# A change to a kernel

A Trainium2 kernel in raw Bass. Each change is traced through the code before it is run; then its result is given, and at the end why.

## The inputs

From the reference program:

~~~python
kernel_name = 'mk_conv_preact_d1_conv_nhwc256_90a124'
_drawn_inputs = setup_inputs
def setup_inputs(seed: int = 0):
    np.random.seed(seed)
    _w = jnp.asarray
    def _rec_inputs():
        import jax
        import jax.numpy as jnp
        _gk = jax.random.key(seed)
        x = -0.0003929 + 0.9999 * jax.random.normal(jax.random.fold_in(_gk, 1), (16, 64, 64, 256), jnp.float32)
        return x
    x = _rec_inputs()
    def _L0_conv_setup():
        import jax, jax.numpy as jnp
        import numpy as np
        B, H, W, C = (16, 64, 64, 256)
        key = jax.random.key(seed)
        k1, k2, k3 = jax.random.split(key, 3)
        x = jax.random.normal(k1, (B, H, W, C), dtype=jnp.float32)
        W_qkv = jax.random.normal(k2, (C, 3 * C), dtype=jnp.float32) / np.sqrt(C)
        W_out = jax.random.normal(k3, (C, C), dtype=jnp.float32) / np.sqrt(C)
        b_out = jnp.zeros((C,), dtype=jnp.float32)
        return {'x': x, 'W_qkv': W_qkv, 'W_out': W_out, 'b_out': b_out}
    _L0_conv_all = _L0_conv_setup()
    _L0_conv_in = {k: v for k, v in _L0_conv_all.items() if k in ('W_qkv', 'W_out', 'b_out', )}
    del _L0_conv_all
    return {
        "x": x,
        "L0_conv_W_qkv": _L0_conv_in["W_qkv"],
        "L0_conv_W_out": _L0_conv_in["W_out"],
        "L0_conv_b_out": _L0_conv_in["b_out"],
    }
def setup_inputs(seed=0):
    import zlib
    import numpy as np
    out = dict(_drawn_inputs(seed))
    spreads = {'L0_conv_b_out': (0.0, 0.1)}
    factors = {}
    for name, (base, spread) in spreads.items():
        noise = np.random.default_rng([zlib.crc32(name.encode()), seed]).standard_normal(out[name].shape)
        drawn = base * np.exp(spread * noise) if base else spread * noise
        out[name] = jnp.asarray(drawn.astype(out[name].dtype))
    for name, factor in factors.items():
        out[name] = (out[name] * factor).astype(out[name].dtype)
    return out
~~~

## The kernel

This version passes the check below. Parts that the changes do not touch are left out, as marked.

~~~python
from contextlib import ExitStack
import concourse.bass as bass
from concourse import mybir
ALU = mybir.AluOpType
ACT = mybir.ActivationFunctionType
AX_X = mybir.AxisListType.X
F32 = mybir.dt.float32
F32R = mybir.dt.float32r
P = 128
GROUPS = 32
EPS = 1e-5
TILES = 4
CH = TILES * P
NCH = 8
HALF = NCH // 2
DOUBLED = (0, 1, 2)
EMIT_ORDER = (3, 4, 5, 6, 7, 0, 1, 2)
X_SLOTS = 4
E_SLOTS = 3
S_SLOTS = 4
O_SLOTS = 2
XS_AFTER = {0: (4, 8), 2: (8, 12), 3: (12, 16)}
FIRST_XT = (8, 11, 15)
def build(nc: bass.Bass, xt: bass.AP, xn: bass.AP, w: bass.AP, b_out: bass.AP, out: bass.AP):
    B, _, _, CB, _ = xt.shape
    C = CB * P
    GC = C // GROUPS
    assert CB == 2 and xt.shape[1] == NCH and P % GC == 0 and B % 4 == 0 and B >= 8
    xt_chunks = xt.rearrange("b j p c n -> (b j) p (c n)")
    xt_halves = xt.rearrange("b j p c n -> (b j) p c n")
    xn_chunks = xn.rearrange("b j p t c -> (b j) p (t c)")
    out_chunks = out.rearrange("b j h p n -> (b j) p h n")
    with ExitStack() as ctx:
        def sb(name, shape, dt=F32):
            return ctx.enter_context(nc.sbuf_tensor(name, shape, dt))
        def psum(name, shape):
            return ctx.enter_context(nc.psum_tensor(name, shape, F32))
        def sem(name):
            return ctx.enter_context(nc.semaphore(name))
        XT = NCH + len(DOUBLED)
        xt_hi = sb("xt_hi", [P, XT, CB, CH], F32R)
        with nc.sbuf_tensor("xt_raw", [P, XT, CB, CH], F32) as xt_raw:
            pass
        xt_lo = sb("xt_lo", [P, XT, CB, CH], F32R)
        with nc.sbuf_tensor("e_raw", [P, NCH, TILES, C], F32) as e_raw:
            pass
        e_lo = sb("e_lo", [P, NCH, TILES, C], F32R)
        e_hi = sb("e_hi", [P, E_SLOTS, TILES, C], F32R)
        x_hi = sb("x_hi", [P, X_SLOTS, TILES, C + 2], F32R)
        with nc.sbuf_tensor("x_raw", [P, X_SLOTS, TILES, C], F32) as x_raw:
# ... lines 51 to 53 left out
        with nc.sbuf_tensor("w_setup", [P, 2, CB, C], F32) as w_setup:
# ... lines 55 to 59 left out
        with nc.sbuf_tensor("u_last", [P, CB, C], F32) as u_last:
            pass
        wk_lo = sb("wk_lo", [P, CB, C], F32R)
        with nc.sbuf_tensor("wq_t", [P, CB, C], F32) as wq_t:
# ... lines 64 to 75 left out
        grp = sb("grp", [P, P])
        mx = sb("mx", [P, C])
        with nc.sbuf_tensor("acc", [P, CB, C], F32) as acc:
# ... lines 79 to 83 left out
        with nc.sbuf_tensor("u_sb", [P, CB, C], F32) as u_sb:
# ... lines 85 to 89 left out
        mv = sb("mv", [P, CB, 2])
        dev = sb("dev", [P, CB])
        var2 = sb("var2", [P, CB])
        var_eps = sb("var_eps", [P, CB])
        neg_mean = sb("neg_mean", [P, 2, CB])
        rstd = sb("rstd", [P, 2, CB])
        m_blk = sb("m_blk", [P, 2, CB])
# ... lines 97 to 100 left out
        z0 = sb("z0", [P, CB])
        z = sb("z", [P, CB])
        rz = sb("rz", [P, CB])
        b_mean = sb("b_mean", [P, CB])
        bias = sb("bias", [P, CB])
        ps_k = psum("ps_k", [P, 2, 2, 2 * C])
        ps_g0 = psum("ps_g0", [P, CB, CH])
        ps_e = psum("ps_e", [P, CB, CH])
        ps_g = (ps_g0, ps_e)
        wk_loaded = sem("wk_loaded")
        wvo_loaded = sem("wvo_loaded")
        wq_loaded = sem("wq_loaded")
        b_loaded = sem("b_loaded")
        xt_loaded = [sem(f"xt_loaded{j}") for j in range(NCH)]
        x_loaded = [sem(f"x_loaded{s}") for s in range(X_SLOTS)]
        xs_loaded = [sem(f"xs_loaded{s}") for s in range(S_SLOTS)]
        stored = [sem(f"stored{s}") for s in range(O_SLOTS)]
        filled = sem("filled")
        consts_ready = sem("consts_ready")
# ... lines 120 to 122 left out
        mv_ready = sem("mv_ready")
        mean_ps = sem("mean_ps")
        mean_read = sem("mean_read")
        var2_ready = sem("var2_ready")
        var_ps = sem("var_ps")
        var_eps_ready = sem("var_eps_ready")
        rstd_ready = sem("rstd_ready")
        wk_hi_ready = sem("wk_hi_ready")
# ... lines 131 to 137 left out
        max_done = sem("max_done")
        t_ps = sem("t_ps")
        m_blk_ready = sem("m_blk_ready")
        bc_ps = sem("bc_ps")
        m_all_ready = sem("m_all_ready")
        dm_ready = sem("dm_ready")
        alpha_ready = sem("alpha_ready")
        sub_done = sem("sub_done")
        e_ready = sem("e_ready")
        e_hi_ready = sem("e_hi_ready")
        e_lo_ready = sem("e_lo_ready")
        g_ps = sem("g_ps")
        acc0_ready = sem("acc0_ready")
        z0_ready = sem("z0_ready")
        z_ready = sem("z_ready")
        rz_ready = sem("rz_ready")
        acc_hi_ready = sem("acc_hi_ready")
        acc_lo_ready = sem("acc_lo_ready")
        u_hi_ready = sem("u_hi_ready")
# ... lines 157 to 164 left out
        m_full_ready = sem("m_full_ready")
        m_lo_ready = sem("m_lo_ready")
        b_mean_ready = sem("b_mean_ready")
        bias_ps = sem("bias_ps")
        bias_ready = sem("bias_ready")
        e_ps = sem("e_ps")
        o_ready = sem("o_ready")
        def slot(j, parity):
            return NCH + DOUBLED.index(j) if parity and j in DOUBLED else j
        def images(engine, period):
            for b in range(B):
                period(b, b % 2, b < B - 1, b < B - 2)
        def combined(b):
            return (u_sb, m_hi, m_lo) if b < B - 1 else (u_last, wk_hi, wk_lo)
        def late(b, u, h):
            return b == B - 2 and CB * u + h >= CB * NCH - 3
        LATE = ((NCH - 2, 1), (NCH - 1, 0), (NCH - 1, 1))
        block = ctx.enter_context(nc.Block())
        @block.sync
        def _(sp):
            def row(ap, n):
                return ap[bass.ds(n, 1)].rearrange("a p n -> (a p) n")
            def load_xt(b, parity, j):
                sp.dma_start(xt_raw[:, slot(j, parity)].rearrange("p c n -> p (c n)"),
                             row(xt_chunks, b * NCH + j)).then_inc(xt_loaded[j], 16)
            def load_x(b, j):
                sp.dma_start(x_raw[:, j % X_SLOTS].rearrange("p t c -> p (t c)"),
                             row(xn_chunks, b * NCH + j)).then_inc(x_loaded[j % X_SLOTS], 16)
            def load_xs(b, q):
                src = xt_halves[bass.ds(b * NCH + q // CB, 1)][:, :, q % CB, :].rearrange("a p n -> (a p) n")
                sp.dma_start(xs[:, q % S_SLOTS, :], src).then_inc(xs_loaded[q % S_SLOTS], 16)
            def store(b, u):
                sp.wait_ge(o_ready, b * (CB * NCH) + CB * u + CB)
                sp.dma_start(out_chunks[bass.ds(b * NCH + EMIT_ORDER[u], 1)].rearrange("a p h n -> (a p) h n"),
                             o_stage[:, u % O_SLOTS]).then_inc(stored[u % O_SLOTS], 16)
# ... lines 200 to 202 left out
            for i, to in ((2, wv_t), (3, wo)):
                sp.dma_start(to, w[:, i]).then_inc(wvo_loaded, 16)
            for q in range(S_SLOTS):
                load_xs(1, q)
            sp.dma_start(wq_t[:], w[:, 1]).then_inc(wq_loaded, 16)
            sp.dma_start(b_col[:], b_out).then_inc(b_loaded, 16)
            for q in range(S_SLOTS, CB * NCH):
# ... lines 210 to 213 left out
                if q in FIRST_XT:
                    j = FIRST_XT.index(q)
                    sp.wait_ge(xt_hi_ready, j + 1)
                    load_xt(1, 1, j)
            def period(b, parity, more, more2):
                for j in range(X_SLOTS, NCH):
                    sp.wait_ge(g_ps, b * NCH + (j - X_SLOTS + 1))
                    load_x(b, j)
                if not more:
                    for u in range(LATE[0][0], NCH):
                        store(b - 1, u)
                if more2:
                    for q in range(S_SLOTS):
                        sp.wait_ge(bn_done, b * (NCH * CB) + 2 * NCH * CB - S_SLOTS + q + 1)
                        load_xs(b + 2, q)
                if more:
                    for j in range(X_SLOTS):
                        sp.wait_ge(g_ps, b * NCH + (j + NCH - X_SLOTS + 1))
                        load_x(b + 1, j)
                for u, j in enumerate(EMIT_ORDER):
                    if more2 or (more and j not in DOUBLED):
                        sp.wait_ge(e_ps, b * (CB * NCH) + CB * u + CB)
                        if j in DOUBLED:
                            load_xt(b + 2, parity, j)
                        else:
                            load_xt(b + 1, 1 - parity, j)
                    if not late(b, u, CB - 1):
                        store(b, u)
                    if more2 and u in XS_AFTER:
                        for q in range(*XS_AFTER[u]):
                            sp.wait_ge(bn_done, b * (NCH * CB) + 2 * NCH * CB + q - S_SLOTS + 1)
                            load_xs(b + 2, q)
# ... lines 246 to 249 left out
        def _(pool):
            nc.gpsimd.memset(one_col[:], 1.0).then_inc(consts_ready, 1)
            nc.gpsimd.memset(neg_half[:], -0.5).then_inc(consts_ready, 1)
            nc.gpsimd.memset(x_hi[:].bitcast(F32)[:, :, :, C:C + 2], 1.0).then_inc(consts_ready, 1)
            nc.gpsimd.memset(zero_eye[:], 0.0).then_inc(filled, 1)
            pool.wait_ge(filled, 1)
            nc.gpsimd.affine_select(out=ident, in_=ident, compare_op=ALU.not_equal, fill=1.0, base=0,
                                    pattern=[[-1, P]], channel_multiplier=1).then_inc(consts_ready, 1)
            nc.gpsimd.memset(grp[:], 1.0 / GC).then_inc(filled, 1)
            pool.wait_ge(filled, 2)
            g3 = grp[:].rearrange("p (g i) -> p g i", i=GC)
            nc.gpsimd.affine_select(out=g3, in_=g3, compare_op=ALU.is_ge, fill=0.0, base=0,
                                    pattern=[[-GC, P // GC], [0, GC]], channel_multiplier=1).then_inc(filled, 1)
            pool.wait_ge(filled, 3)
            nc.gpsimd.affine_select(out=g3, in_=g3, compare_op=ALU.is_ge, fill=0.0, base=GC - 1,
                                    pattern=[[GC, P // GC], [0, GC]], channel_multiplier=-1).then_inc(consts_ready, 1)
            def xt_low(b, parity, j, first=False):
                pool.wait_ge(xt_hi_ready, b * NCH + (j + 1))
                if first:
                    pool.wait_ge(bn_done, CB * (j + 1))
                s = slot(j, parity)
                nc.gpsimd.tensor_tensor(xt_lo[:, s], xt_raw[:, s], xt_hi[:, s].bitcast(F32),
                                        ALU.subtract).then_inc(xt_lo_ready, 1)
            def x_low(b, j):
                pool.wait_ge(x_hi_ready, b * NCH + (j + 1))
                s = j % X_SLOTS
                nc.gpsimd.tensor_tensor(x_lo[:, s], x_raw[:, s], x_hi[:, s, :, 0:C].bitcast(F32),
                                        ALU.subtract).then_inc(x_lo_ready, 1)
            def rstd_of(b, parity):
                pool.wait_ge(var_eps_ready, b + 1)
                nc.gpsimd.tensor_tensor(rstd[:, parity], var_eps[:], neg_half[:], ALU.pow).then_inc(rstd_ready, 1)
            for j in range(5):
                xt_low(0, 0, j, first=True)
            rstd_of(0, 0)
            pool.wait_ge(wk_ready, 1)
            for j in range(5, NCH):
                xt_low(0, 0, j, first=True)
            for j in range(X_SLOTS):
                x_low(0, j)
            pool.wait_ge(setup_sb, 3)
            nc.gpsimd.tensor_tensor(wq_lo[:], wq_t[:], wq_hi[:].bitcast(F32), ALU.subtract).then_inc(wq_lo_ready, 1)
            def period(b, parity, more, more2):
                n, np_ = b + 1, 1 - parity
                if more:
                    xt_low(n, np_, 0)
                    rstd_of(n, np_)
                for j in range(HALF, NCH):
                    x_low(b, j)
                if more:
                    pool.wait_ge(wk_ready, n + 1)
                    xt_low(n, np_, 1)
                    pool.wait_ge(u_lo_ready, b * CB + CB)
                    xt_low(n, np_, 2)
                    for j in range(X_SLOTS):
                        x_low(n, j)
                    for j in range(3, NCH):
                        xt_low(n, np_, j)
            images(pool, period)
        @block.tensor
        def _(pe):
            def k_mm(parity, j, t, ws, xs_, c, start, stop):
                return nc.tensor.matmul(ps_k[:, j % 2, t // 2, (t % 2) * C:(t % 2 + 1) * C],
                                        (xt_hi, xt_lo)[xs_][:, slot(j, parity), c, t * P:(t + 1) * P],
                                        (wk_hi, wk_lo)[ws][:, c, :],
                                        start=start, stop=stop, skip_group_check=True)
            def keys_high(b, parity, j, t0, t1):
                if t0 == 0:
                    pe.wait_ge(xt_hi_ready, b * NCH + (j + 1))
                    if j == 0:
                        pe.wait_ge(wk_ready, b + 1)
                    if j >= 2:
                        pe.wait_ge(max_done, b * (TILES * NCH) + TILES * (j - 1))
                for t in range(t0, t1):
                    for ws in (0, 1):
                        for c in range(CB):
                            k_mm(parity, j, t, ws, 0, c, t % 2 == 0 and ws == 0 and c == 0, False)
            def first_keys_high():
                pe.wait_ge(xt_hi_ready, 1)
                for ws in (0, 1):
                    for t in range(TILES):
                        for c in range(CB):
                            if t == 0:
                                pe.wait_ge((wk_hi_ready, wk_ready)[ws], 1)
                            k_mm(0, 0, t, ws, 0, c, t % 2 == 0 and ws == 0 and c == 0, False)
            def keys_low(b, parity, j, t0, t1):
                pe.wait_ge(xt_lo_ready, b * NCH + (j + 1))
                for t in range(t0, t1):
                    for c in range(CB):
                        last = k_mm(parity, j, t, 0, 1, c, False, c == CB - 1)
                    if t % 2 == 1:
                        last.then_inc(k_ps, 1)
            def keys(b, parity, j):
                keys_high(b, parity, j, 0, TILES)
                keys_low(b, parity, j, 0, TILES)
            def keys_tiles(b, parity, j, t0, t1):
                for t in range(t0, t1):
                    keys_high(b, parity, j, t, t + 1)
                    keys_low(b, parity, j, t, t + 1)
            def turn_max(b, blk):
                to = (ps_g0, ps_k[:, 0])[blk]
                pe.wait_ge(max_done, b * (TILES * NCH) + TILES * HALF * (blk + 1))
                for d in range(CB):
                    last = nc.tensor.transpose(to[:, 0, d * P:(d + 1) * P], mx[:, d * P:(d + 1) * P], ident)
                last.then_inc(t_ps, 1)
            def spread_max(b, blk):
                to = (ps_g0, ps_k[:, 0])[blk]
                pe.wait_ge(m_blk_ready, b * 2 + (blk + 1))
                for d in range(CB):
                    last = nc.tensor.matmul(to[:, 1, d * P:(d + 1) * P],
                                            m_blk[:, blk, d:d + 1].broadcast_to([P, P]), ident,
                                            start=(d == 0), stop=True, skip_group_check=True)
                last.then_inc(bc_ps, 1)
            def stats_mean(b):
                pe.wait_ge(mv_ready, b + 1)
                nc.tensor.matmul(ps_k[:, 1, 0, 0:CB], grp[:], mv[:, :, 0], start=True, stop=True).then_inc(mean_ps, 1)
            def stats_var(b):
                pe.wait_ge(var2_ready, b + 1)
                nc.tensor.matmul(ps_k[:, 1, 1, 0:CB], grp[:], var2[:], start=True, stop=True).then_inc(var_ps, 1)
            def gather_high(b, j):
                pe.wait_ge(e_hi_ready, b * NCH + (j + 1))
                if j == 0:
                    pe.wait_ge(sub_done, b * NCH + HALF)
                if j == HALF and not (isinstance(b, int) and b == 0):
                    pe.wait_ge(o_ready, b * (CB * NCH) - (len(LATE) if b == B - 1 else 0))
                pe.wait_ge(x_lo_ready, b * NCH + (j + 1))
                for t in range(TILES):
                    for d in range(CB):
                        w_ = e_hi[:, j % E_SLOTS, t, d * P:(d + 1) * P]
                        nc.tensor.matmul(ps_g[j // HALF][:, d, 0:C + 2], w_, x_hi[:, j % X_SLOTS, t, :],
                                         start=(j % HALF == 0 and t == 0), stop=False, skip_group_check=True)
                        nc.tensor.matmul(ps_g[j // HALF][:, d, 0:C], w_, x_lo[:, j % X_SLOTS, t, :],
                                         start=False, stop=False, skip_group_check=True)
            def gather_low(b, j):
                pe.wait_ge(e_lo_ready, b * NCH + (j + 1))
                for t in range(TILES):
                    for d in range(CB):
                        last = nc.tensor.matmul(ps_g[j // HALF][:, d, 0:C + 2], e_lo[:, j, t, d * P:(d + 1) * P],
                                                x_hi[:, j % X_SLOTS, t, :], start=False,
                                                stop=(j % HALF == HALF - 1 and t == TILES - 1),
                                                skip_group_check=True)
                last.then_inc(g_ps, 1)
            def gather(b, j):
                gather_high(b, j)
                gather_low(b, j)
            def combine_u(b):
                _, hi, _ = combined(b)
                for c in range(CB):
                    for d in range(CB):
                        if c == 0:
                            pe.wait_ge(acc_hi_ready, b * CB + (d + 1))
                            if b == 0 and d == 0:
                                pe.wait_ge(wq_lo_ready, 1)
                        for w_ in (wq_hi, wq_lo):
# ... lines 403 to 427 left out
            def bias_sum(b, parity):
                pe.wait_ge(m_full_ready, b + 1)
                for h in range(CB):
                    for c in range(CB):
                        last = nc.tensor.matmul(ps_g0[:, 0, h:h + 1], m_full[:, c, h * P:(h + 1) * P],
                                                neg_mean[:, parity, c:c + 1], start=(h == 0 and c == 0),
                                                stop=(c == CB - 1), skip_group_check=True)
                last.then_inc(bias_ps, 1)
            def out_psum(b, u, h):
                if late(b, u, h):
                    return (ps_k[:, 1, 0, :], ps_k[:, 1, 1, :], ps_k[:, 0, 0, :])[LATE.index((u, h))]
                return ps_e[:, h, :]
# ... lines 440 to 453 left out
            def emit_low(b, parity, u, h):
                if u == 0 and h == 0:
                    pe.wait_ge(m_lo_ready, b + 1)
                _, _, lo = combined(b)
                s = slot(EMIT_ORDER[u], parity)
                for c in range(CB):
                    last = nc.tensor.matmul(out_psum(b, u, h), lo[:, c, h * P:(h + 1) * P], xt_hi[:, s, c, :],
                                            start=False, stop=(c == CB - 1), skip_group_check=True)
                last.then_inc(e_ps, 1)
            def emit(b, parity, u):
                for h in range(CB):
                    if not late(b, u, h):
                        emit_high(b, parity, u, h)
                        emit_low(b, parity, u, h)
            def emit_late(b, parity, i):
                emit_high(b, parity, *LATE[i])
                emit_low(b, parity, *LATE[i])
# ... lines 471 to 480 left out
            keys_low(0, 0, 0, 0, TILES)
            for j in range(1, HALF):
                keys(0, 0, j)
            pe.wait_ge(wq_loaded, 16)
            for d in range(CB):
                last = nc.tensor.matmul(ps_e[:, 0, 0:C], one_col[:].broadcast_to([P, P]), wq_t[:, d, :],
                                        start=(d == 0), stop=(d == CB - 1))
            last.then_inc(setup_ps, 1)
            pe.wait_ge(wvo_lo_ready, 1)
            turn_max(0, 0)
            keys(0, 0, 4)
            spread_max(0, 0)
            for j in range(5, NCH):
                keys(0, 0, j)
            def period(b, parity, more, more2):
                n, np_ = b + 1, 1 - parity
                gather_high(b, 0)
                turn_max(b, 1)
                if more:
                    stats_mean(n)
                gather_low(b, 0)
                gather_high(b, 1)
                spread_max(b, 1)
                if more:
                    stats_var(n)
                gather_low(b, 1)
                for j in range(2, NCH):
                    gather(b, j)
                if more:
                    keys_tiles(n, np_, 0, 0, 4)
                else:
                    emit_late(b - 1, np_, 0)
                combine_u(b)
                if more:
                    keys_tiles(n, np_, 1, 0, 2)
                else:
                    emit_late(b - 1, np_, 1)
                combine_m(b)
                if more:
                    keys_tiles(n, np_, 1, 2, 4)
                else:
                    emit_late(b - 1, np_, 2)
                emit_high(b, parity, 0, 0)
                bias_sum(b, parity)
                emit_low(b, parity, 0, 0)
                emit_high(b, parity, 0, 1)
                emit_low(b, parity, 0, 1)
                if more:
                    keys(n, np_, 2)
                emit(b, parity, 1)
                for u in range(2, NCH):
                    emit(b, parity, u)
                    if more:
                        if u == 3:
                            turn_max(n, 0)
                        if u < NCH - 1:
                            keys(n, np_, u + 1)
                        if u == 3:
                            spread_max(n, 0)
            images(pe, period)
        @block.scalar
        def _(act):
            def xt_high(b, parity, j):
                act.wait_ge(xt_loaded[j], b * 16 + 16)
                s = slot(j, parity)
                nc.scalar.activation(xt_hi[:, s], xt_raw[:, s], ACT.Copy).then_inc(xt_hi_ready, 1)
            def x_high(b, j):
                act.wait_ge(x_loaded[j % X_SLOTS], b * 32 + 16 * (j // X_SLOTS) + 16)
                s = j % X_SLOTS
                nc.scalar.activation(x_hi[:, s, :, 0:C], x_raw[:, s], ACT.Copy).then_inc(x_hi_ready, 1)
            def keys_out(b, j, h):
                act.wait_ge(k_ps, b * (2 * NCH) + (2 * j + h + 1))
                nc.scalar.activation(e_raw[:, j, 2 * h:2 * h + 2, :].rearrange("p t c -> p (t c)"),
                                     ps_k[:, j % 2, h, :], ACT.Copy).then_inc(k_out, 1)
            def exps(b, j):
                act.wait_ge(sub_done, b * NCH + (j + 1))
                if j >= E_SLOTS:
                    act.wait_ge(g_ps, b * NCH + (j - E_SLOTS + 1))
                nc.scalar.activation(e_hi[:, j % E_SLOTS], e_raw[:, j], ACT.Exp).then_inc(e_hi_ready, 1)
                nc.scalar.activation(e_raw[:, j], e_raw[:, j], ACT.Exp).then_inc(e_ready, 1)
            def scales(b):
                act.wait_ge(dm_ready, b + 1)
                nc.scalar.activation(alpha[:], dm[:], ACT.Exp).then_inc(alpha_ready, 1)
            def wk_high(b, parity):
                act.wait_ge(rstd_ready, b + 1)
                for c in range(CB):
                    last = nc.scalar.activation(wk_hi[:, c, :], wk[:, c, :], ACT.Copy, scale=rstd[:, parity, c:c + 1])
                last.then_inc(wk_hi_ready, 1)
            def acc_high(b):
                act.wait_ge(rz_ready, b + 1)
                for d in range(CB):
                    act.wait_ge(acc_ready, b * CB + (d + 1))
                    nc.scalar.activation(combined(b)[1][:, d, :], acc[:, d, :], ACT.Copy,
                                         scale=rz[:, d:d + 1]).then_inc(acc_hi_ready, 1)
            def u_high(b, parity):
                for c in range(CB):
                    act.wait_ge(u_ready, b * CB + (c + 1))
                    nc.scalar.activation(u_hi[:, c, :], combined(b)[0][:, c, :], ACT.Copy,
                                         scale=rstd[:, parity, c:c + 1]).then_inc(u_hi_ready, 1)
            def emit_half(b, u, h):
                act.wait_ge(e_ps, b * (CB * NCH) + (CB * u + h + 1))
                if u == 0 and h == 0:
                    act.wait_ge(bias_ready, b + 1)
                if h == 0 and (b or u >= O_SLOTS):
                    act.wait_ge(stored[u % O_SLOTS], b * (16 * NCH // O_SLOTS) + 16 * (u // O_SLOTS))
                src = ps_e[:, h, :]
                if late(b, u, h):
                    src = (ps_k[:, 1, 0, :], ps_k[:, 1, 1, :], ps_k[:, 0, 0, :])[LATE.index((u, h))]
                nc.scalar.activation(o_stage[:, u % O_SLOTS, h, :], src, ACT.Identity,
                                     bias=bias[:, h:h + 1]).then_inc(o_ready, 1)
            def emit(b, u):
                for h in range(CB):
                    if not late(b, u, h):
                        emit_half(b, u, h)
            for j in range(NCH):
                xt_high(0, 0, j)
            act.wait_ge(wk_loaded, 16)
            wk_high(0, 0)
            act.wait_ge(consts_ready, 5)
            act.wait_ge(setup_ps, 1)
            nc.scalar.activation(wvo_hi[:], ps_g0[:, :, 0:C], ACT.Copy).then_inc(setup_sb, 1)
            for j in range(X_SLOTS):
                x_high(0, j)
                keys_out(0, j, 0)
                keys_out(0, j, 1)
            act.wait_ge(setup_ps, 2)
            nc.scalar.activation(wq_sum[:], ps_e[:, 0, 0:C], ACT.Copy).then_inc(setup_sb, 1)
            nc.scalar.activation(wq_hi[:], wq_t[:], ACT.Copy).then_inc(setup_sb, 1)
            for j in range(4, NCH):
                keys_out(0, j, 0)
                keys_out(0, j, 1)
                if j >= 5:
                    exps(0, j - 5)
            def period(b, parity, more, more2):
                n, np_ = b + 1, 1 - parity
                if more:
# ... lines 617 to 630 left out
                def both_out(j):
                    if more:
                        keys_out(n, j, 0)
                        keys_out(n, j, 1)
# ... lines 635 to 683 left out
        def _(dve):
            def bn_first(j):
                dve.wait_ge(xt_loaded[j], 16)
                for c in range(CB):
                    nc.vector.bn_stats(bn[:, c, j, :], xt_raw[:, j, c, :]).then_inc(bn_done, 1)
            def bn_half(b, q):
                dve.wait_ge(xs_loaded[q % S_SLOTS], b * (16 * NCH * CB // S_SLOTS) - 16 * NCH * CB // S_SLOTS
                            + 16 * (q // S_SLOTS) + 16)
                if q == 0:
                    dve.wait_ge(mv_ready, b)
                nc.vector.bn_stats(bn[:, q % CB, q // CB, :], xs[:, q % S_SLOTS, :]).then_inc(bn_done, 1)
            def bn_sum(b):
                dve.wait_ge(bn_done, b * (NCH * CB) + NCH * CB)
                nc.vector.memset(wait_holder[:], 0.0)
                for c in range(CB):
                    last = nc.vector.bn_aggr(mv[:, c, :], bn[:, c, :, :].rearrange("p k s -> p (k s)"))
                last.then_inc(mv_ready, 1)
            def mean_of(b, parity):
                dve.wait_ge(mean_ps, b + 1)
                nc.vector.tensor_tensor(dev[:], mv[:, :, 0], ps_k[:, 1, 0, 0:CB], ALU.subtract)
                nc.vector.tensor_scalar(neg_mean[:, parity, :], ps_k[:, 1, 0, 0:CB], -1.0, None,
                                        ALU.mult).then_inc(mean_read, 1)
                dve.wait_ge(mean_read, b + 1)
                for c in range(CB):
                    last = nc.vector.tensor_scalar(var2[:, c:c + 1], dev[:, c:c + 1], dev[:, c:c + 1], mv[:, c, 1:2],
                                                   ALU.mult, ALU.add)
                last.then_inc(var2_ready, 1)
            def var_of(b):
                dve.wait_ge(var_ps, b + 1)
                nc.vector.tensor_scalar(var_eps[:], ps_k[:, 1, 1, 0:CB], EPS, None, ALU.add).then_inc(var_eps_ready, 1)
            def wk_low(b, parity):
                dve.wait_ge(wk_hi_ready, b + 1)
                for c in range(CB):
                    last = nc.vector.scalar_tensor_tensor(out=wk_lo[:, c, :], in0=wk[:, c, :],
                                                          scalar=rstd[:, parity, c:c + 1],
                                                          in1=wk_hi[:, c, :].bitcast(F32),
                                                          op0=ALU.mult, op1=ALU.subtract)
                last.then_inc(wk_ready, 1)
            def key_max(b, j, h):
                dve.wait_ge(k_out, b * (2 * NCH) + (2 * j + h + 1))
                for t in (2 * h, 2 * h + 1):
                    tile = ps_k[:, j % 2, h, (t % 2) * C:(t % 2 + 1) * C]
                    if j % HALF == 0 and t == 0:
                        if j or b:
                            dve.wait_ge(t_ps, b * 2 + j // HALF)
                        nc.vector.tensor_copy(mx[:], tile).then_inc(max_done, 1)
                    else:
                        dve.wait_ge(max_done, b * (TILES * NCH) + (TILES * j + t))
                        nc.vector.tensor_tensor(mx[:], tile, mx[:], ALU.max).then_inc(max_done, 1)
            def key_maxes(b, j):
                key_max(b, j, 0)
                key_max(b, j, 1)
            def block_max(b, blk):
                src = (ps_g0, ps_k[:, 0])[blk]
                dve.wait_ge(t_ps, b * 2 + (blk + 1))
                nc.vector.tensor_reduce(m_blk[:, blk, :], src[:, 0, 0:C].rearrange("p (d n) -> p d n", d=CB),
                                        AX_X, ALU.max).then_inc(m_blk_ready, 1)
            def block_scales(b):
                dve.wait_ge(m_blk_ready, b * 2 + 2)
                nc.vector.tensor_reduce(m_all[:], m_blk[:].rearrange("p k d -> p d k"), AX_X,
                                        ALU.max).then_inc(m_all_ready, 1)
                dve.wait_ge(m_all_ready, b + 1)
                nc.vector.tensor_tensor(dm[:], m_blk[:], m_all[:].unsqueeze(1).broadcast_to([P, 2, CB]),
                                        ALU.subtract).then_inc(dm_ready, 1)
            def shift(b, j):
                blk = j // HALF
                src = (ps_g0, ps_k[:, 0])[blk]
                if j % HALF == 0:
                    dve.wait_ge(bc_ps, b * 2 + (blk + 1))
                nc.vector.tensor_tensor(e_raw[:, j], e_raw[:, j],
                                        src[:, 1, 0:C].unsqueeze(1).broadcast_to([P, TILES, C]),
                                        ALU.subtract).then_inc(sub_done, 1)
            def e_low(b, j):
                dve.wait_ge(e_ready, b * NCH + (j + 1))
                nc.vector.tensor_tensor(e_lo[:, j], e_raw[:, j], e_hi[:, j % E_SLOTS].bitcast(F32),
                                        ALU.subtract).then_inc(e_lo_ready, 1)
            def take_first(b):
                dve.wait_ge(g_ps, b * NCH + HALF)
                dve.wait_ge(alpha_ready, b + 1)
                nc.vector.tensor_tensor(z0[:], ps_g0[:, :, C], alpha[:, 0, :], ALU.mult).then_inc(z0_ready, 1)
                for d in range(CB):
                    last = nc.vector.tensor_scalar(acc[:, d, :], ps_g0[:, d, 0:C], alpha[:, 0, d:d + 1], None, ALU.mult)
                last.then_inc(acc0_ready, 1)
            def take_second(b):
                dve.wait_ge(g_ps, b * NCH + NCH)
                dve.wait_ge(z0_ready, b + 1)
                for d in range(CB):
                    last = nc.vector.scalar_tensor_tensor(out=z[:, d:d + 1], in0=ps_e[:, d, C:C + 1],
                                                          scalar=alpha[:, 1, d:d + 1], in1=z0[:, d:d + 1],
                                                          op0=ALU.mult, op1=ALU.add)
                last.then_inc(z_ready, 1)
                dve.wait_ge(z_ready, b + 1)
                nc.vector.reciprocal(rz[:], z[:]).then_inc(rz_ready, 1)
                dve.wait_ge(acc0_ready, b + 1)
                for d in range(CB):
                    nc.vector.scalar_tensor_tensor(out=acc[:, d, :], in0=ps_e[:, d, 0:C], scalar=alpha[:, 1, d:d + 1],
                                                   in1=acc[:, d, :], op0=ALU.mult, op1=ALU.add).then_inc(acc_ready, 1)
            def acc_low(b):
                for d in range(CB):
                    dve.wait_ge(acc_hi_ready, b * CB + (d + 1))
                    nc.vector.scalar_tensor_tensor(out=acc_lo[:, d, :], in0=acc[:, d, :], scalar=rz[:, d:d + 1],
                                                   in1=combined(b)[1][:, d, :].bitcast(F32), op0=ALU.mult,
                                                   op1=ALU.subtract).then_inc(acc_lo_ready, 1)
            def mean_bias(b, parity):
                if b == 0:
                    dve.wait_ge(b_loaded, 16)
                nc.vector.tensor_tensor(b_mean[:], b_col[:], neg_mean[:, parity, :],
                                        ALU.subtract).then_inc(b_mean_ready, 1)
            def take_u(b, parity):
                for c in range(CB):
                    dve.wait_ge(u_ps, b * CB + (c + 1))
                    nc.vector.scalar_tensor_tensor(out=combined(b)[0][:, c, :], in0=wq_sum[:],
                                                   scalar=neg_mean[:, parity, c:c + 1], in1=ps_g0[:, c, 0:C],
                                                   op0=ALU.mult, op1=ALU.add).then_inc(u_ready, 1)
            def u_low(b, parity):
                for c in range(CB):
                    dve.wait_ge(u_hi_ready, b * CB + (c + 1))
                    nc.vector.scalar_tensor_tensor(out=combined(b)[2][:, c, :], in0=combined(b)[0][:, c, :],
                                                   scalar=rstd[:, parity, c:c + 1],
                                                   in1=u_hi[:, c, :].bitcast(F32), op0=ALU.mult,
                                                   op1=ALU.subtract).then_inc(u_lo_ready, 1)
            def take_m(b, parity):
                for i in range(CB):
# ... lines 807 to 818 left out
                nc.vector.tensor_tensor(combined(b)[2][:], m_full[:], combined(b)[1][:].bitcast(F32),
                                        ALU.subtract).then_inc(m_lo_ready, 1)
            def bias_of(b):
                dve.wait_ge(bias_ps, b + 1)
                dve.wait_ge(b_mean_ready, b + 1)
                if not (isinstance(b, int) and b == 0):
                    dve.wait_ge(o_ready, b * (CB * NCH))
                nc.vector.tensor_tensor(bias[:], ps_g0[:, 0, 0:CB], b_mean[:], ALU.add).then_inc(bias_ready, 1)
            for j in range(NCH):
                bn_first(j)
            bn_sum(0)
            mean_of(0, 0)
            var_of(0)
            dve.wait_ge(rstd_ready, 1)
            bn_half(1, 0)
            wk_low(0, 0)
            for q in range(1, 4):
                bn_half(1, q)
            dve.wait_ge(setup_sb, 1)
            nc.vector.tensor_tensor(wvo_lo[:], ps_g0[:, :, 0:C], wvo_hi[:].bitcast(F32),
                                    ALU.subtract).then_inc(wvo_lo_ready, 1)
            for j in range(HALF):
                key_maxes(0, j)
                for q in range(4 + 2 * j, 6 + 2 * j if j < HALF - 1 else 11):
                    bn_half(1, q)
            block_max(0, 0)
            for q in range(11, 14):
                bn_half(1, q)
            key_maxes(0, 4)
            bn_half(1, 14)
            shift(0, 0)
            key_maxes(0, 5)
            shift(0, 1)
            bn_half(1, 15)
            shift(0, 2)
            key_maxes(0, 6)
            e_low(0, 0)
            shift(0, 3)
            bn_sum(1)
            key_maxes(0, 7)
            e_low(0, 1)
            def period(b, parity, more, more2):
                n, np_ = b + 1, 1 - parity
                def bn_halves(q0, q1):
                    if more2:
                        for q in range(q0, q1):
                            bn_half(b + 2, q)
                block_max(b, 1)
                if more:
                    mean_of(n, np_)
                block_scales(b)
                mean_bias(b, parity)
                shift(b, 4)
                if more:
                    var_of(n)
                if b == 0:
                    e_low(0, 2)
                e_low(b, 3)
                shift(b, 5)
                e_low(b, 4)
                take_first(b)
                shift(b, 6)
                e_low(b, 5)
                shift(b, 7)
                e_low(b, 6)
                e_low(b, 7)
                if more:
                    wk_low(n, np_)
                take_second(b)
                acc_low(b)
                if more:
                    key_max(n, 0, 0)
                take_u(b, parity)
                if more:
                    key_max(n, 0, 1)
                u_low(b, parity)
                take_m(b, parity)
                bias_of(b)
                if not more:
                    return
                key_maxes(n, 1)
                bn_halves(0, 4)
                key_maxes(n, 2)
                bn_halves(4, 8)
                key_maxes(n, 3)
                block_max(n, 0)
# ... lines 905 to 921 left out
def kernel(**inputs):
# ... lines 923 to 926 left out
    B, H, W, C = x.shape
    CB = C // P
# ... lines 929 to 936 left out
    for name, a in (("xt", xt), ("xn", xn), ("w", w), ("b_out", b_out)):
        arrays[f"in_{name}_dram"] = a
        args.append(nc.dram_tensor(f"in_{name}_dram", a.shape, mybir.dt.from_np(a.dtype), kind="ExternalInput").ap())
    o = nc.dram_tensor("out_0_dram", (B, NCH, CB, P, CH), F32, kind="ExternalOutput").ap()
# ... lines 941 to 945 left out
~~~

## The check

Each version is built for the chip and then run in the instruction-level simulator with its race detector on. The run must end, and the outputs must be finite and agree with the reference within bounds. A version can fail by a data race, a semaphore race, a deadlock, NaN or inf, wrong values, a read of memory that it has not written, or a refusal by the build. The simulator fills memory that was never written with NaN and refuses most reads of bytes that still belong to an earlier tile. The race detector takes semaphore waits and drains, with what follows from them, as order. Queue order serves between TensorE's matmuls and transposes, except in the row-tile case below; on another engine it does not order a compute instruction's write after an earlier compute instruction's read, whatever the distance. It also counts as data races, when nothing orders them, two engines on one PSUM bank and 32-partition quadrant, reads included; two matmuls from different row tiles of one tiling mode into one bank and quadrant; and two Pool instructions in which different Q7 cores both read or both write the same 16 partitions, the cores being counted from each operand's start partition. A wait on an engine's compute instruction covers its earlier compute instructions. Most reads of SBUF or PSUM bytes last written under another tensor's name are refused, padding included.

## Change 1, to the kernel above

~~~diff
--- before.py
+++ after.py
@@ -21,6 +21,7 @@
 O_SLOTS = 2
 XS_AFTER = {0: (4, 8), 2: (8, 12), 3: (12, 16)}
 FIRST_XT = (8, 11, 15)
+POOL_LOW = 3
 def build(nc: bass.Bass, xt: bass.AP, xn: bass.AP, w: bass.AP, b_out: bass.AP, out: bass.AP):
     B, _, _, CB, _ = xt.shape
     C = CB * P
@@ -107,6 +108,7 @@
         ps_g0 = psum("ps_g0", [P, CB, CH])
         ps_e = psum("ps_e", [P, CB, CH])
         ps_g = (ps_g0, ps_e)
+        ps_exp = ps_k[:, 1].rearrange("p h n -> p (h n)")
         wk_loaded = sem("wk_loaded")
         wvo_loaded = sem("wvo_loaded")
         wq_loaded = sem("wq_loaded")
@@ -144,6 +146,7 @@
         alpha_ready = sem("alpha_ready")
         sub_done = sem("sub_done")
         e_ready = sem("e_ready")
+        e_lo_first = sem("e_lo_first")
         e_hi_ready = sem("e_hi_ready")
         e_lo_ready = sem("e_lo_ready")
         g_ps = sem("g_ps")
@@ -174,6 +177,10 @@
         def images(engine, period):
             for b in range(B):
                 period(b, b % 2, b < B - 1, b < B - 2)
+        def e_lo_count(b, j):
+            return b * NCH + j + 1 - POOL_LOW
+        def stats_psum(b, which):
+            return ps_k[:, 0, 0, C + which * CB:C + (which + 1) * CB] if b == 1 else ps_k[:, 1, which, 0:CB]
         def combined(b):
             return (u_sb, m_hi, m_lo) if b < B - 1 else (u_last, wk_hi, wk_lo)
         def late(b, u, h):
@@ -275,6 +282,10 @@
                 s = j % X_SLOTS
                 nc.gpsimd.tensor_tensor(x_lo[:, s], x_raw[:, s], x_hi[:, s, :, 0:C].bitcast(F32),
                                         ALU.subtract).then_inc(x_lo_ready, 1)
+            def first_e_low(j):
+                pool.wait_ge(e_ready, j + 1)
+                nc.gpsimd.tensor_tensor(e_lo[:, j], e_raw[:, j], e_hi[:, j % E_SLOTS].bitcast(F32),
+                                        ALU.subtract).then_inc(e_lo_first, 1)
             def rstd_of(b, parity):
                 pool.wait_ge(var_eps_ready, b + 1)
                 nc.gpsimd.tensor_tensor(rstd[:, parity], var_eps[:], neg_half[:], ALU.pow).then_inc(rstd_ready, 1)
@@ -288,18 +299,24 @@
                 x_low(0, j)
             pool.wait_ge(setup_sb, 3)
             nc.gpsimd.tensor_tensor(wq_lo[:], wq_t[:], wq_hi[:].bitcast(F32), ALU.subtract).then_inc(wq_lo_ready, 1)
+            for j in range(POOL_LOW):
+                first_e_low(j)
             def period(b, parity, more, more2):
                 n, np_ = b + 1, 1 - parity
                 if more:
                     xt_low(n, np_, 0)
-                    rstd_of(n, np_)
+                    if b:
+                        rstd_of(n, np_)
                 for j in range(HALF, NCH):
                     x_low(b, j)
+                    if b == 0 and j == NCH - 2:
+                        rstd_of(n, np_)
                 if more:
                     pool.wait_ge(wk_ready, n + 1)
                     xt_low(n, np_, 1)
                     pool.wait_ge(u_lo_ready, b * CB + CB)
                     xt_low(n, np_, 2)
+                    pool.wait_ge(m_lo_ready, b + 1)
                     for j in range(X_SLOTS):
                         x_low(n, j)
                     for j in range(3, NCH):
@@ -361,10 +378,10 @@
                 last.then_inc(bc_ps, 1)
             def stats_mean(b):
                 pe.wait_ge(mv_ready, b + 1)
-                nc.tensor.matmul(ps_k[:, 1, 0, 0:CB], grp[:], mv[:, :, 0], start=True, stop=True).then_inc(mean_ps, 1)
+                nc.tensor.matmul(stats_psum(b, 0), grp[:], mv[:, :, 0], start=True, stop=True).then_inc(mean_ps, 1)
             def stats_var(b):
                 pe.wait_ge(var2_ready, b + 1)
-                nc.tensor.matmul(ps_k[:, 1, 1, 0:CB], grp[:], var2[:], start=True, stop=True).then_inc(var_ps, 1)
+                nc.tensor.matmul(stats_psum(b, 1), grp[:], var2[:], start=True, stop=True).then_inc(var_ps, 1)
             def gather_high(b, j):
                 pe.wait_ge(e_hi_ready, b * NCH + (j + 1))
                 if j == 0:
@@ -380,7 +397,10 @@
                         nc.tensor.matmul(ps_g[j // HALF][:, d, 0:C], w_, x_lo[:, j % X_SLOTS, t, :],
                                          start=False, stop=False, skip_group_check=True)
             def gather_low(b, j):
-                pe.wait_ge(e_lo_ready, b * NCH + (j + 1))
+                if b == 0 and j < POOL_LOW:
+                    pe.wait_ge(e_lo_first, j + 1)
+                else:
+                    pe.wait_ge(e_lo_ready, e_lo_count(b, j))
                 for t in range(TILES):
                     for d in range(CB):
                         last = nc.tensor.matmul(ps_g[j // HALF][:, d, 0:C + 2], e_lo[:, j, t, d * P:(d + 1) * P],
@@ -496,16 +516,20 @@
                 n, np_ = b + 1, 1 - parity
                 gather_high(b, 0)
                 turn_max(b, 1)
-                if more:
+                if more and b:
                     stats_mean(n)
                 gather_low(b, 0)
                 gather_high(b, 1)
                 spread_max(b, 1)
-                if more:
+                if more and b:
                     stats_var(n)
                 gather_low(b, 1)
                 for j in range(2, NCH):
                     gather(b, j)
+                    if b == 0 and j == 3:
+                        stats_mean(n)
+                    if b == 0 and j == 4:
+                        stats_var(n)
                 if more:
                     keys_tiles(n, np_, 0, 0, 4)
                 else:
@@ -557,7 +581,12 @@
                 if j >= E_SLOTS:
                     act.wait_ge(g_ps, b * NCH + (j - E_SLOTS + 1))
                 nc.scalar.activation(e_hi[:, j % E_SLOTS], e_raw[:, j], ACT.Exp).then_inc(e_hi_ready, 1)
-                nc.scalar.activation(e_raw[:, j], e_raw[:, j], ACT.Exp).then_inc(e_ready, 1)
+                if j > HALF:
+                    act.wait_ge(e_lo_ready, e_lo_count(b, j - 1))
+                if j == HALF and 0 < b < B - 1:
+                    act.wait_ge(var_eps_ready, b + 2)
+                to = ps_exp if j >= HALF else e_raw[:, j].rearrange("p t c -> p (t c)")
+                nc.scalar.activation(to, e_raw[:, j].rearrange("p t c -> p (t c)"), ACT.Exp).then_inc(e_ready, 1)
             def scales(b):
                 act.wait_ge(dm_ready, b + 1)
                 nc.scalar.activation(alpha[:], dm[:], ACT.Exp).then_inc(alpha_ready, 1)
@@ -700,8 +729,8 @@
                 last.then_inc(mv_ready, 1)
             def mean_of(b, parity):
                 dve.wait_ge(mean_ps, b + 1)
-                nc.vector.tensor_tensor(dev[:], mv[:, :, 0], ps_k[:, 1, 0, 0:CB], ALU.subtract)
-                nc.vector.tensor_scalar(neg_mean[:, parity, :], ps_k[:, 1, 0, 0:CB], -1.0, None,
+                nc.vector.tensor_tensor(dev[:], mv[:, :, 0], stats_psum(b, 0), ALU.subtract)
+                nc.vector.tensor_scalar(neg_mean[:, parity, :], stats_psum(b, 0), -1.0, None,
                                         ALU.mult).then_inc(mean_read, 1)
                 dve.wait_ge(mean_read, b + 1)
                 for c in range(CB):
@@ -710,7 +739,7 @@
                 last.then_inc(var2_ready, 1)
             def var_of(b):
                 dve.wait_ge(var_ps, b + 1)
-                nc.vector.tensor_scalar(var_eps[:], ps_k[:, 1, 1, 0:CB], EPS, None, ALU.add).then_inc(var_eps_ready, 1)
+                nc.vector.tensor_scalar(var_eps[:], stats_psum(b, 1), EPS, None, ALU.add).then_inc(var_eps_ready, 1)
             def wk_low(b, parity):
                 dve.wait_ge(wk_hi_ready, b + 1)
                 for c in range(CB):
@@ -755,7 +784,9 @@
                                         ALU.subtract).then_inc(sub_done, 1)
             def e_low(b, j):
                 dve.wait_ge(e_ready, b * NCH + (j + 1))
-                nc.vector.tensor_tensor(e_lo[:, j], e_raw[:, j], e_hi[:, j % E_SLOTS].bitcast(F32),
+                exact = ps_exp if j >= HALF else e_raw[:, j].rearrange("p t c -> p (t c)")
+                nc.vector.tensor_tensor(e_lo[:, j].rearrange("p t c -> p (t c)"), exact,
+                                        e_hi[:, j % E_SLOTS].bitcast(F32).rearrange("p t c -> p (t c)"),
                                         ALU.subtract).then_inc(e_lo_ready, 1)
             def take_first(b):
                 dve.wait_ge(g_ps, b * NCH + HALF)
@@ -839,30 +870,42 @@
                                     ALU.subtract).then_inc(wvo_lo_ready, 1)
             for j in range(HALF):
                 key_maxes(0, j)
-                for q in range(4 + 2 * j, 6 + 2 * j if j < HALF - 1 else 11):
+                for q in ((4, 5), (6, 7), (8,), ())[j]:
                     bn_half(1, q)
             block_max(0, 0)
-            for q in range(11, 14):
+            for q in range(9, 12):
                 bn_half(1, q)
             key_maxes(0, 4)
-            bn_half(1, 14)
             shift(0, 0)
             key_maxes(0, 5)
             shift(0, 1)
-            bn_half(1, 15)
             shift(0, 2)
             key_maxes(0, 6)
-            e_low(0, 0)
             shift(0, 3)
-            bn_sum(1)
             key_maxes(0, 7)
-            e_low(0, 1)
-            def period(b, parity, more, more2):
+            def first_gather():
+                block_max(0, 1)
+                block_scales(0)
+                mean_bias(0, 0)
+                bn_half(1, 12)
+                bn_half(1, 13)
+                shift(0, 4)
+                e_low(0, 3)
+                bn_half(1, 14)
+                bn_half(1, 15)
+                bn_sum(1)
+                shift(0, 5)
+                e_low(0, 4)
+                mean_of(1, 1)
+                take_first(0)
+                shift(0, 6)
+                var_of(1)
+                e_low(0, 5)
+                shift(0, 7)
+                e_low(0, 6)
+                e_low(0, 7)
+            def gather_steps(b, parity, more):
                 n, np_ = b + 1, 1 - parity
-                def bn_halves(q0, q1):
-                    if more2:
-                        for q in range(q0, q1):
-                            bn_half(b + 2, q)
                 block_max(b, 1)
                 if more:
                     mean_of(n, np_)
@@ -871,8 +914,6 @@
                 shift(b, 4)
                 if more:
                     var_of(n)
-                if b == 0:
-                    e_low(0, 2)
                 e_low(b, 3)
                 shift(b, 5)
                 e_low(b, 4)
@@ -882,6 +923,16 @@
                 shift(b, 7)
                 e_low(b, 6)
                 e_low(b, 7)
+            def period(b, parity, more, more2):
+                n, np_ = b + 1, 1 - parity
+                def bn_halves(q0, q1):
+                    if more2:
+                        for q in range(q0, q1):
+                            bn_half(b + 2, q)
+                if b == 0:
+                    first_gather()
+                else:
+                    gather_steps(b, parity, more)
                 if more:
                     wk_low(n, np_)
                 take_second(b)
~~~

### Trace

1. The diff, in order.
- `POOL_LOW = 3`: a constant.
- `ps_exp`: a flat view of `ps_k[:, 1]`, two banks.
- `e_lo_first`: a new semaphore.
- `e_lo_count`, `stats_psum`: count and address helpers.
- Pool: `first_e_low` for j = 0..2 of image 0; `rstd_of(1)` moves behind `x_low(0, 6)`; a wait on `m_lo_ready` before `x_low(n, ..)`.
- PE: statistics use `stats_psum`; image 1's move behind `gather(0, 3)` and `gather(0, 4)`; `gather_low` waits change.
- ACT: the exact Exp of j >= 4 goes to `ps_exp`, with waits on `e_lo_ready` and `var_eps_ready`.
- DVE: `e_low` reads `ps_exp` for j >= 4; image 0 has its own sequence, with `bn_half` and `bn_sum(1)` moved.

2. Shapes and legality. `ps_k` is [128, 2, 2, 512], so `ps_exp` holds 2*512 = 1024 fp32, equal to TILES*C = 4*256. The h step of 512 merges. ACT writes fp32 into PSUM, which the Trainium skill's PSUM page allows (4-byte dtypes). `e_low` has one PSUM input, `ps_exp`, and one SBUF input, `e_hi`, so the limit of one PSUM tensor input is kept. `first_e_low` runs on Pool with j < 4, where `e_raw`, `e_hi` and `e_lo` are all SBUF. `e_hi` has rows of C, so its flat view is contiguous.

3. Counts of `e_lo_ready`. Image 0 gives DVE increments for j = 3..7, five. `e_lo_count(0,3)` = 1, `(0,7)` = 5, `(1,0)` = 8+1-3 = 6, `(2,0)` = 14. The increments for image 1 run 6..13. `e_lo_first` has only Pool as producer and is awaited at 1, 2, 3. Both fit one producer each.

4. `e_raw` is opened and closed just before `e_lo`, so the two appear to share bytes. Could `e_low(b, 4)` overwrite bytes that ACT still reads? It waits `e_ready`, attached to the second Exp, which covers the first. Pool's `first_e_low` waits `e_ready` at j + 1 likewise. Next image's `keys_out(n, j)` rewrites `e_raw[:, j]` whole after `k_ps`, and PE issues the keys of n after all gathers of b, which waited on the low parts. `shift` then reads bytes written under the name `e_raw`; `gather_low` reads bytes written under `e_lo`.

5. Does `exps(b, 4)` write `ps_k[:, 1]` over unread keys? The readers are `keys_out(b, 7, h)` on ACT and `key_max(b, 7, h)` on DVE. Queue order on ACT does not order that write after the read. The chain is `keys_out` -> `k_out` -> `key_max` -> later `shift(b, 4)` -> `sub_done` >= 8b + 5, which `exps` waits for. Both readers are covered.

6. Successive j. `exps(b, 5)` waits `e_lo_ready` at `e_lo_count(b, 4)`, so DVE has read j = 4 from both banks before ACT overwrites them; j = 6 and 7 alike. `e_low(b, j)` waits for `e_ready`, and ACT's next write to those banks waits for that same read. No bank overlap arises between ACT and DVE.

7. After `ps_exp`: PE writes `ps_k[:, 1]` with keys of n, j = 1, which has no `max_done` wait. Is it free? Keys of j = 0 wait `wk_ready` n + 1; `wk_low(n)` follows `e_low(b, 7)` on DVE in both image 0 and others. In the last image `emit_late` follows `gather(b, 7)`, whose wait is `e_lo_count(b, 7)`. The k matmuls begin each bank with start=True, so ACT's contents do not leak into sums.

8. Statistics for image n >= 2 remain in `ps_k[:, 1]`, which `exps(b, 4)` now overwrites. It waits `var_eps_ready` at b + 2, given by `var_of(b + 1)`, the last reader. For b = B - 1 there are none, and the condition excludes it. No cycle: `stats_var(n)` is issued before `gather_low(b, 1)`, and `exps(b, 4)` needs `g_ps` 8b + 2 anyway; `var_of(n)` stands before `e_low(b, 4)` on DVE.

9. Image 1's statistics lie in `ps_k[:, 0, 0, 256:260]`. The same bank holds the maxima at 0:256, read by `block_max(0, 1)`. `stats_mean(1)` waits `mv_ready` 2, from `bn_sum(1)`, later on DVE. The shifts of j = 4..7 read bank [0, 1], a different one. `stats_var` waits `var2_ready`, after the mean was read. The next writer, keys(1, 0), waits `wk_ready` 2, after `var_of(1)`. Mean uses 256:258 and variance 258:260.

10. Is image 0 free of a cycle? DVE: `block_max(0, 1)` needs `turn_max` behind `gather_high(0, 0)`, which needs shifts 0..3 (done earlier) and x low parts. `shift(0, 4)` needs `spread_max(0, 1)`, behind `gather_low(0, 0)`, which needs Pool's first low part; Pool needs `exps(0, 0..2)`, printed in ACT's prologue. `e_low(0, 3)` needs `exps(0, 3)`, `g_ps` 1. `mean_of(1)` needs `gather(0, 3)` and `mv_ready` 2, both available. `var_of(1)` needs `gather(0, 4)`, hence `e_low(0, 4)`, earlier on DVE, and `x_low(0, 4)`, before `rstd_of(1)` on Pool. `exps(0, 6)` needs `e_low(0, 5)`, after `var_of(1)`; no return edge shows.

11. ACT's order of `wk_high(1)` against `exps` and `x_high(0, 6)` is in left-out lines. `rstd_of(1)` now follows `x_low(0, 6)`; a `wk_high(1)` ahead of `x_high(0, 6)` or of `exps(0, 4)` would hang. Nothing printed shows that, so it remains a residue.

12. `bn_half(1, q)`: 0; 1..3; 4,5; 6,7; 8; 9..11; 12,13; 14,15. All sixteen occur, in order, before `bn_sum(1)`. SP's prologue loads up to q = 15 reuse the slot of q = 11, done before `first_gather`. The exact wait there is in left-out lines. SP then waits `g_ps` 1..4, and afterwards `bn_done` 29..32, reached independently of those loads.

13. Pool's `m_lo_ready` wait. PE before `combine_m(b)` uses xt low parts 0 and 1 of n; `keys(n, 2)` uses 2, placed ahead of the wait. `x_low(n, ..)` serves `gather(n, ..)` and low part 3 serves `keys(n, 3)` after `emit(b, 2)`. `take_m(b)` needs none of them in the printed calls; its body is partly left out.

14. Other reuse. `e_hi` slot 0 is overwritten by `exps(0, 3)` after `g_ps` 1, itself after Pool's read through `e_lo_first`. DVE's `e_low(1, 0)` over Pool's `e_lo[:, 0]` follows `take_second(0)`, which waited `g_ps` 8. `var_of(1)` writes `var_eps` after DVE waited `rstd_ready` 1. The removed `e_low(0, 0..2)` on DVE are replaced exactly by Pool's three.

15. Forecast: no fault found. The riskiest access is ACT's write to `ps_exp`, closed by `sub_done` for j = 4, `e_lo_count(b, j - 1)` afterwards and `var_eps_ready` for the statistics. The remaining doubt is a hang through ACT's unseen order in image 0. A pass is expected.

Verdict before the run: it passes the check (chance of passing: 83 in 100).

### Result

The version passed the check. It also gave the right result on a Trainium2 chip.

## Why change 1 passed

A near version failed with a data race:

~~~text
PsumBankConflict: PSUM bank conflict (core 0): DVE READ(ps_k) and the earlier PE WRITE(ps_k) both use PSUM bank 0, partitions 0-31, and nothing orders them: the earlier instruction is PE instruction #741 and engine DVE is only synchronized with PE instructions through #740.
Prior Instruction I-2779 :  PE Matmult wait:S[mv_ready]>=3 out=[dt.float32@ps_k_set+256:[[2048, 128], [1, 2]]] in=[dt.float32@mv_set:[[4, 128], [2, 2]], dt.float32@grp_set:[[128, 128], [1, 128]]] start_tensor_calc=True stop_tensor_calc=True tile_size=(128, 128) tile_position=(0, 0)  update:S[mean_ps]++1
[cut]
~~~

From that version to this one (the hunks that bear on the fault; 3 others are left out):

~~~diff
--- before.py
+++ after.py
@@ -109,5 +109,4 @@
         ps_e = psum("ps_e", [P, CB, CH])
         ps_g = (ps_g0, ps_e)
-        ps_mean, ps_var = ps_k[:, 0, 0, C:C + CB], ps_k[:, 0, 0, C + CB:C + 2 * CB]
         ps_exp = ps_k[:, 1].rearrange("p h n -> p (h n)")
         wk_loaded = sem("wk_loaded")
@@ -181,4 +180,6 @@
         def e_lo_count(b, j):
             return b * NCH + j + 1 - POOL_LOW
+        def stats_psum(b, which):
+            return ps_k[:, 0, 0, C + which * CB:C + (which + 1) * CB] if b == 1 else ps_k[:, 1, which, 0:CB]
         def combined(b):
             return (u_sb, m_hi, m_lo) if b < B - 1 else (u_last, wk_hi, wk_lo)
@@ -378,8 +379,8 @@
             def stats_mean(b):
                 pe.wait_ge(mv_ready, b + 1)
-                nc.tensor.matmul(ps_mean, grp[:], mv[:, :, 0], start=True, stop=True).then_inc(mean_ps, 1)
+                nc.tensor.matmul(stats_psum(b, 0), grp[:], mv[:, :, 0], start=True, stop=True).then_inc(mean_ps, 1)
             def stats_var(b):
                 pe.wait_ge(var2_ready, b + 1)
-                nc.tensor.matmul(ps_var, grp[:], var2[:], start=True, stop=True).then_inc(var_ps, 1)
+                nc.tensor.matmul(stats_psum(b, 1), grp[:], var2[:], start=True, stop=True).then_inc(var_ps, 1)
             def gather_high(b, j):
                 pe.wait_ge(e_hi_ready, b * NCH + (j + 1))
~~~

The easiest place to break was the PSUM bank of the group statistics. `ps_exp` takes both banks of `ps_k[:, 1]`; the near version moved every image's statistics to bank 0, `ps_k[:, 0, 0, C:...]`, beside the maxima.

The message names a PE write at `ps_k_set+256` waiting `mv_ready` >= 3: `stats_mean(2)`, issued in period 1 right after `turn_max(1, 1)`. The DVE read is likely `block_max(1, 1)`, which reads `src[:, 0, 0:C]` in bank 0 and waits only on `t_ps`, so it is ordered after #740 and not #741. Columns differ, the bank does not. The rule is in the message, the check and the Trainium skill's PSUM page: two engines on one bank and quadrant need order, whatever the columns.

Here `stats_psum` gives bank 0 only to `b == 1`. `stats_mean(1)` then waits `mv_ready` >= 2 from `bn_sum(1)`, which `first_gather` places after `block_max(0, 1)`, so that read is covered. Later images use `ps_k[:, 1, which, 0:CB]`, as the earlier passing kernel did. There the new exact Exp could collide, and `act.wait_ge(var_eps_ready, b + 2)` holds it behind `var_of(b + 1)`. The near version on a chip: not run.

The trace in hindsight. Step 9 decided it: `mv_ready` 2 comes from `bn_sum(1)`, behind `block_max(0, 1)` on DVE, so image 1's statistics may share bank 0. Step 8 closed the later images with `var_eps_ready` at b + 2. The closing step named `ps_exp` as the riskiest access and included that wait, though the near failure arose in bank 0, between the statistics and the maxima.

Steps 11, 12 and 13 rested partly on left-out lines: ACT's order of `wk_high(1)`, SP's prologue waits and the body of `take_m`. Step 14's place for `e_low(1, 0)` is also unprinted. The run ended without a hang or race, which settles those doubts for this version.

To carry over. When a small PSUM result moves into a bank that another engine still reads, check that the write's wait covers that read, since disjoint columns do not separate them. Check it for each image whose instruction order differs.
